# Reordered TensorEngine steps in the attention phase, a new PSUM bank for the fourth output tile, and filler matmuls that keep the array warm

A Trainium2 kernel in raw Bass, reviewed for correctness before it was run.

## The reference

~~~python
import numpy as np
import jax
import jax.numpy as jnp
def _softmax(x, axis=-1):
    return jax.nn.softmax(x, axis=axis)
def _gelu(x):
    return jax.nn.gelu(x, approximate=True)
def _silu(x):
    return jax.nn.silu(x)
def _sigmoid(x):
    return jax.nn.sigmoid(x)
def _layernorm(x, axis=-1, eps=1e-05):
    m = jnp.mean(x, axis=axis, keepdims=True)
    v = jnp.var(x, axis=axis, keepdims=True)
    return (x - m) / jnp.sqrt(v + eps)
def _scatter_add(tgt, idx, src, axis=0):
    return tgt.at[idx].add(src)
def _segment_sum(src, seg, n):
    return jax.ops.segment_sum(src, seg, n)
kernel_name = 'mk_flamingo_gated_d1_seqx_r2_5f55a1'
def setup_inputs(seed: int=0):
    np.random.seed(seed)
    _w = jnp.asarray
    def _rec_inputs():
        import jax
        import jax.numpy as jnp
        _rk = jax.random.key(seed)
        x = -0.000125 + 0.9999 * jax.random.normal(jax.random.fold_in(_rk, 1), (8, 512, 512), jnp.float32)
        _lenS = 512 - jax.random.randint(jax.random.fold_in(_rk, 7), (8,), 0, max(1, 512 // 4) + 1, jnp.int32)
        _lenS2 = 512 - jax.random.randint(jax.random.fold_in(_rk, 8), (8,), 0, max(1, 512 // 4) + 1, jnp.int32)
        _ctx_1024P = jax.random.normal(jax.random.fold_in(_rk, 11), (8, 16, 512), jnp.float32)
        _ctx_1024c = jax.random.dirichlet(jax.random.fold_in(_rk, 511), 0.3 * jnp.ones((16,), jnp.float32), (8, 512))
        _ctx_1024t = jnp.einsum('bsk,bkd->bsd', _ctx_1024c, _ctx_1024P)
        _ctx_1024t = _ctx_1024t * jax.lax.rsqrt(jnp.mean(jnp.square(_ctx_1024t)) + 1e-12) * 0.953939
        ctx_1024 = -1.52775e-05 + 0.999936 * (_ctx_1024t + 0.3 * jax.random.normal(jax.random.fold_in(_rk, 611), (8, 512, 512), jnp.float32))
        _g = jax.random.normal(jax.random.fold_in(_rk, 9001), (2, 1), jnp.float32)
        _g = jnp.sign(_g) * jnp.maximum(jnp.abs(_g), 1.0) + (_g == 0) * 1.0
        g_xattn = _g[0]
        g_ffn = _g[1]
        return (x, ctx_1024, g_xattn, g_ffn)
    x, ctx_1024, g_xattn, g_ffn = _rec_inputs()
    def _L0_xattn_setup():
        import jax, jax.numpy as jnp
        import numpy as np
        N_HEADS = 4
        IN_FEATURES = 512
        def _channel_attention(qm, km, vm, scale):
            b, n, c = qm.shape
            d = c // N_HEADS
            qh = qm.reshape(b, n, N_HEADS, d).transpose(0, 2, 3, 1)
            kh = km.reshape(b, n, N_HEADS, d).transpose(0, 2, 3, 1)
            vh = vm.reshape(b, n, N_HEADS, d).transpose(0, 2, 3, 1)
            scores = jnp.einsum('bhdn,bhen->bhde', qh, kh) * scale
            attn = jax.nn.softmax(scores, axis=-1)
            out = jnp.einsum('bhde,bhen->bhdn', attn, vh)
            return out.transpose(0, 3, 1, 2).reshape(b, n, c)
        key = jax.random.key(seed)
        ks = jax.random.split(key, 20)
        B, HW, C = (2, 8192, 512)
        inp = {'q': jax.random.normal(ks[0], (B, HW, C), dtype=jnp.float32), 'k': jax.random.normal(ks[1], (B, HW, C), dtype=jnp.float32), 'v': jax.random.normal(ks[2], (B, HW, C), dtype=jnp.float32)}
        names = ['wqg', 'bqg', 'wkg', 'bkg', 'wvg', 'bvg', 'wql', 'bql', 'wkl', 'bkl', 'wvl', 'bvl', 'wp', 'bp']
        for i, n in enumerate(names):
            inp[n] = jax.random.normal(ks[3 + i], (C,), dtype=jnp.float32)
        return inp
    _L0_xattn_all = _L0_xattn_setup()
    _L0_xattn_in = {k: v for k, v in _L0_xattn_all.items() if k in ('wqg', 'bqg', 'wkg', 'bkg', 'wvg', 'bvg', 'wql', 'bql', 'wkl', 'bkl', 'wvl', 'bvl', 'wp', 'bp')}
    del _L0_xattn_all
    def _L0_ffn_setup():
        import jax, jax.numpy as jnp
        import numpy as np
        QP = 127.0
        MIN_RANGE = 1e-06
        def _ste_round(x):
            return x + jax.lax.stop_gradient(jnp.round(x) - x)
        def _quant_per_tensor(x):
            scale = jnp.maximum(jnp.max(jnp.abs(x)), MIN_RANGE) / QP
            return (_ste_round(x / scale), scale)
        def _qlinear(x2d, w, b):
            xq, sx = _quant_per_tensor(x2d)
            wq, sw = _quant_per_tensor(w)
            out = jnp.matmul(xq, wq.T) + b[None, :]
            return out * (sw * sx)
        key = jax.random.key(seed)
        k = jax.random.split(key, 5)
        B, N, D, H = (8, 512, 512, 2048)
        return {'x': jax.random.normal(k[0], (B, N, D), dtype=jnp.float32), 'w1': jax.random.normal(k[1], (H, D), dtype=jnp.float32) * 0.02, 'b1': jax.random.normal(k[2], (H,), dtype=jnp.float32) * 0.02, 'w2': jax.random.normal(k[3], (D, H), dtype=jnp.float32) * 0.02, 'b2': jax.random.normal(k[4], (D,), dtype=jnp.float32) * 0.02}
    _L0_ffn_all = _L0_ffn_setup()
    _L0_ffn_in = {k: v for k, v in _L0_ffn_all.items() if k in ('w1', 'b1', 'w2', 'b2')}
    del _L0_ffn_all
    return {'x': x, 'ctx_1024': ctx_1024, 'g_xattn': g_xattn, 'g_ffn': g_ffn, 'L0_xattn_wqg': _L0_xattn_in['wqg'], 'L0_xattn_bqg': _L0_xattn_in['bqg'], 'L0_xattn_wkg': _L0_xattn_in['wkg'], 'L0_xattn_bkg': _L0_xattn_in['bkg'], 'L0_xattn_wvg': _L0_xattn_in['wvg'], 'L0_xattn_bvg': _L0_xattn_in['bvg'], 'L0_xattn_wql': _L0_xattn_in['wql'], 'L0_xattn_bql': _L0_xattn_in['bql'], 'L0_xattn_wkl': _L0_xattn_in['wkl'], 'L0_xattn_bkl': _L0_xattn_in['bkl'], 'L0_xattn_wvl': _L0_xattn_in['wvl'], 'L0_xattn_bvl': _L0_xattn_in['bvl'], 'L0_xattn_wp': _L0_xattn_in['wp'], 'L0_xattn_bp': _L0_xattn_in['bp'], 'L0_ffn_w1': _L0_ffn_in['w1'], 'L0_ffn_b1': _L0_ffn_in['b1'], 'L0_ffn_w2': _L0_ffn_in['w2'], 'L0_ffn_b2': _L0_ffn_in['b2']}
def reference(x, ctx_1024, g_xattn, g_ffn, L0_xattn_wqg, L0_xattn_bqg, L0_xattn_wkg, L0_xattn_bkg, L0_xattn_wvg, L0_xattn_bvg, L0_xattn_wql, L0_xattn_bql, L0_xattn_wkl, L0_xattn_bkl, L0_xattn_wvl, L0_xattn_bvl, L0_xattn_wp, L0_xattn_bp, L0_ffn_w1, L0_ffn_b1, L0_ffn_w2, L0_ffn_b2):
    import jax
    import jax.numpy as jnp
    def _L0_xattn_ref(q, k, v, wqg, bqg, wkg, bkg, wvg, bvg, wql, bql, wkl, bkl, wvl, bvl, wp, bp):
        import jax, jax.numpy as jnp
        import numpy as np
        N_HEADS = 4
        IN_FEATURES = 512
        def _channel_attention(qm, km, vm, scale):
            b, n, c = qm.shape
            d = c // N_HEADS
            qh = qm.reshape(b, n, N_HEADS, d).transpose(0, 2, 3, 1)
            kh = km.reshape(b, n, N_HEADS, d).transpose(0, 2, 3, 1)
            vh = vm.reshape(b, n, N_HEADS, d).transpose(0, 2, 3, 1)
            scores = jnp.einsum('bhdn,bhen->bhde', qh, kh) * scale
            attn = jax.nn.softmax(scores, axis=-1)
            out = jnp.einsum('bhde,bhen->bhdn', attn, vh)
            return out.transpose(0, 3, 1, 2).reshape(b, n, c)
        scale = IN_FEATURES ** (-0.5)
        att_global = _channel_attention(q * wqg + bqg, k * wkg + bkg, v * wvg + bvg, scale)
        att_local = _channel_attention(q * wql + bql, k * wkl + bkl, v * wvl + bvl, scale)
        att = att_global + att_local
        return 2.0 * att * wp + bp
    def _L0_ffn_ref(x, w1, b1, w2, b2):
        import jax, jax.numpy as jnp
        import numpy as np
        QP = 127.0
        MIN_RANGE = 1e-06
        def _ste_round(x):
            return x + jax.lax.stop_gradient(jnp.round(x) - x)
        def _quant_per_tensor(x):
            scale = jnp.maximum(jnp.max(jnp.abs(x)), MIN_RANGE) / QP
            return (_ste_round(x / scale), scale)
        def _qlinear(x2d, w, b):
            xq, sx = _quant_per_tensor(x2d)
            wq, sw = _quant_per_tensor(w)
            out = jnp.matmul(xq, wq.T) + b[None, :]
            return out * (sw * sx)
        B, N, D = x.shape
        h = _qlinear(x.reshape(-1, D), w1, b1)
        h = jax.nn.gelu(h, approximate=False)
        o = _qlinear(h, w2, b2)
        return o.reshape(B, N, -1)
    x = x + jnp.tanh(g_xattn[0]) * _L0_xattn_ref(_layernorm(x, axis=-1), ctx_1024, ctx_1024, L0_xattn_wqg, L0_xattn_bqg, L0_xattn_wkg, L0_xattn_bkg, L0_xattn_wvg, L0_xattn_bvg, L0_xattn_wql, L0_xattn_bql, L0_xattn_wkl, L0_xattn_bkl, L0_xattn_wvl, L0_xattn_bvl, L0_xattn_wp, L0_xattn_bp)
    x = x + jnp.tanh(g_ffn[0]) * _L0_ffn_ref(_layernorm(x, axis=-1), L0_ffn_w1, L0_ffn_b1, L0_ffn_w2, L0_ffn_b2)
    return x
_drawn_inputs = setup_inputs
def setup_inputs(seed=0):
    import zlib
    import numpy as np
    out = dict(_drawn_inputs(seed))
    spreads = {}
    factors = {}
    for name, (base, spread) in spreads.items():
        noise = np.random.default_rng([zlib.crc32(name.encode()), seed]).standard_normal(out[name].shape)
        drawn = base * np.exp(spread * noise) if base else spread * noise
        out[name] = jnp.asarray(drawn.astype(out[name].dtype))
    for name, factor in factors.items():
        out[name] = (out[name] * factor).astype(out[name].dtype)
    return out
~~~

## The kernel before

This version passed the check below.

Parts that the change does not touch are left out, as marked.

~~~python
from contextlib import ExitStack
import concourse.bass as bass
from concourse import mybir
P = 128
F32 = mybir.dt.float32
BF16 = mybir.dt.bfloat16
ALU = mybir.AluOpType
ACT = mybir.ActivationFunctionType
AX = mybir.AxisListType
RMAX = bass.bass_isa.ReduceOp.max
EPS = 1e-5
QP = 127.0
MIN_RANGE = 1e-6
MAGIC = 12582912.0
def gated_xattn_ffn(nc, x, ctx, ctxT, gates, cols, bp, b2, wk, bk_blocks, wk_blocks, bq_rows, w1T, w2T, out):
    B, N, D = x.shape
    HID = w1T.shape[1]
    NH = D // P
    NT = N // P
    KH = HID // P
    T = B * NT
    SCALE = float(D) ** -0.5
    PIECES = 8
    PW = NH * HID // PIECES
    SLOTS = 3
    CH = 4
    CW = KH // CH * N
    SPILLED = B - SLOTS
    HEAD = P + 1
# ... lines 30 to 35 left out
    spill = nc.dram_tensor("spilled_hidden", (SPILLED * CH, P, CW), F32, kind="Internal").ap()
    with ExitStack() as es:
        def sb(name, shape, dt):
            return es.enter_context(nc.sbuf_tensor(name, shape, dt))
        def sem(name):
            return es.enter_context(nc.semaphore(name))
        X = sb("X", [P, B, NT, D], F32)
# ... lines 43 to 65 left out
        Z = sb("Z", [P, 2 * NH], F32)
# ... lines 67 to 78 left out
        w1max4, w2max4 = hmax[:, 0:4], hmax[:, 4:8]
        flat = ring[:, :, :].rearrange("p c n -> p (c n)")
        place = [0]
        def cut(n):
            place[0] += n
            assert place[0] <= 2 * CH * CW
            return flat[:, place[0] - n:place[0]]
        k_sb = [cut(NT * NH * HEAD).rearrange("p (i h e) -> p i h e", i=NT, h=NH) for _ in range(2)]
        cT_sb = [cut(NT * D).rearrange("p (h i n) -> p h i n", h=NH, i=NT) for _ in range(2)]
        q_sb = cut(NT * D).rearrange("p (i h d) -> p i h d", i=NT, h=NH)
        sq_sb = cut(NT * D).rearrange("p (i d) -> p i d", i=NT)
        S_sb = cut(2 * D).rearrange("p (j e) -> p j e", e=P)
        E_sb = cut(2 * D).rearrange("p (j e) -> p j e", e=P)
        dg_sb = cut(2 * D).rearrange("p (j e) -> p j e", e=P)
        M0 = cut(D).rearrange("p (h e) -> p h e", h=NH)
        L_sb = cut(2 * P).rearrange("p (g d) -> p g d", g=2)
        ones = cut(P)
        sel = cut(40)
        w_stage = flat[:, 2 * CH * CW:]
        w2f = w2q[:, :].bitcast(F32)
        Tn_sb = w2f[:, 0:1024].rearrange("p (j e) -> p j e", e=P)
        W2o = w2f[:, 1024:2048].rearrange("p (j e) -> p j e", e=P)
        bvb = w2f[:, 2048:3072].rearrange("p (j e) -> p j e", e=P)
        c_sb = w2f[:, 3072:3584]
        M_sb = [M0, w2f[:, 3584:4096].rearrange("p (h e) -> p h e", h=NH)]
        wk_rows = w2f[:, 0:1024].rearrange("p (j e) -> p j e", e=P)
        Rh = mid[:, 0:512]
        wkm = mid[:, 1024:1536]
        ksum = mid[:, 2048:2560].rearrange("p (h e) -> p h e", h=NH)
        bpt = mid[:, 2560:3072]
        xqT = mid[:, :].bitcast(BF16).rearrange("p (s k n) -> p s k n", s=SLOTS, k=NH)
        b2t = mid[:, 0:512]
        hq = w1q[:, :].rearrange("p (c k n) -> p c k n", c=CH, n=N)
        WQ, BQ, WV, BV = \
            [[colv[:, (4 * g + c) * NH:(4 * g + c + 1) * NH] for g in range(2)] for c in range(4)]
        WP = colv[:, 8 * NH:9 * NH]
        B1 = colv[:, 9 * NH:9 * NH + KH]
        PS = es.enter_context(nc.psum_tensor("PS", [P, 8, 512], F32))
        psG = PS[:, 0:2, 0:2 * HEAD].rearrange("p a (h e) -> p a h e", h=2)
        psR = PS[:, 0:2, :].rearrange("p a (h e) -> p (a h) e", e=P)
        psT = PS[:, 2:4, :].rearrange("p a (h e) -> p (a h) e", e=P)
        psK = PS[0:40, 4, :]
        psA = PS[0:8, 4, 0:P]
        psC = PS[:, 4, :]
        def out_bank(b, i):
            return (5, 6, 7, b - (B - 2) if isinstance(b, int) and b >= B - 2 else 5)[i]
        psX = PS[:, 4:6, :].bitcast(BF16).rearrange("p a (k n) -> p (a k) n", n=N)
        cols_in, gates_in, wk_in, bp_in, blocks_in, b2_in = (sem(n) for n in
            ("cols_in", "gates_in", "wk_in", "bp_in", "blocks_in", "b2_in"))
        x_in = [sem(f"x_in{s}") for s in range(2)]
        k_in = [sem(f"k_in{s}") for s in range(2)]
        cT_in = [sem(f"cT_in{s}") for s in range(2)]
        first_in = sem("first_in")
        w1_in = sem("w1_in")
        w2_in = [sem(f"w2_in{n}") for n in range(2)]
        zeroed = sem("zeroed")
        ident_ready = sem("ident_ready")
        consts = sem("consts")
        tanh_ready = sem("tanh_ready")
        setup = sem("setup")
        bn_done, ln_step, ln1_done, pow_done, nmr_done = (sem(n) for n in
            ("bn_done", "ln_step", "ln1_done", "pow_done", "nmr_done"))
        q_done, ks_step, g_done, sk_done, rh_done = (sem(n) for n in
            ("q_done", "ks_step", "g_done", "sk_done", "rh_done"))
        a_step, aT_done, L_done, r_done = (sem(n) for n in ("a_step", "aT_done", "L_done", "r_done"))
        gw_done, s_done, nb_done, exp_done = (sem(n) for n in ("gw_done", "s_done", "nb_done", "exp_done"))
        rz_done, rw_done, dg_done, t_done, tn_done, tl_done = (sem(n) for n in
            ("rz_done", "rw_done", "dg_done", "t_done", "tn_done", "tl_done"))
        m_done, c_done, csb_done, xc_done = (sem(n) for n in ("m_done", "c_done", "csb_done", "xc_done"))
        o_done, x2_done, nm_done, sq_done, mxd_done = (sem(n) for n in
            ("o_done", "x2_done", "nm_done", "sq_done", "mxd_done"))
        fence_done, ve_done, rstd_done = (sem(n) for n in ("fence_done", "ve_done", "rstd_done"))
        w1_step, w1y_done, w1q_done = (sem(n) for n in ("w1_step", "w1y_done", "w1q_done"))
        w1_all, w2_all, x_all, h_all = (sem(n) for n in ("w1_all", "w2_all", "x_all", "h_all"))
        w2_step, w2y_done, w2q_done = (sem(n) for n in ("w2_step", "w2y_done", "w2q_done"))
        xs_step, xs_pow, scales = (sem(n) for n in ("xs_step", "xs_pow", "scales"))
        y_done, xq_done, xT_done, xqT_done = (sem(n) for n in ("y_done", "xq_done", "xT_done", "xqT_done"))
        h_done, gelu_done, hm_done = (sem(n) for n in ("h_done", "gelu_done", "hm_done"))
        spilled = [sem(f"spilled{s}") for s in range(SLOTS)]
        back_in = [[sem(f"back_in{s}_{c}") for c in range(CH)] for s in range(SLOTS)]
        hs_step, hscale = sem("hs_step"), sem("hscale")
        b2_done, xb_done, hy_done, hq_done = (sem(n) for n in ("b2_done", "xb_done", "hy_done", "hq_done"))
        hq_used = [sem(f"hq_used{c}") for c in range(CH - 1)]
        product_done = sem("product_done")
        out_done, stored = sem("out_done"), sem("stored")
        def loads(b, s):
            return (b - s) * 8 + 16
        def squared(b):
            return q_sb.rearrange("p i h d -> p i (h d)") if isinstance(b, int) and b == B - 1 else sq_sb
        def on(b):
            return not isinstance(b, int) or 0 <= b < B
        def wait(eng, semaphore, n):
            if not isinstance(n, int) or n > 0:
                eng.wait_ge(semaphore, n)
# ... lines 173 to 195 left out
        def _(sp):
            def load_x(b, s):
                wait(sp, bn_done, 4 * (b - 1))
                sp.dma_start(X[:, b, :, :], x_v[b]).then_inc(x_in[s], 16)
            def load_k(b, s):
                wait(sp, ks_step, 3 * (b - 1))
                wait(sp, g_done, b - 1)
                sp.dma_start(k_sb[s][:, :, :, 0:P],
                             ctx_v[b].rearrange("p i (h e) -> p i h e", h=NH)).then_inc(k_in[s], 16)
            def load_cT(b, s):
                wait(sp, o_done, 4 * (b - 1))
                sp.dma_start(cT_sb[s], ctxT[b]).then_inc(cT_in[s], 16)
            def load_w2(q):
# ... lines 209 to 218 left out
            sp.wait_ge(zeroed, 3)
            sp.dma_start(Rh[0:8, :], bk_blocks).then_inc(blocks_in, 16)
            sp.dma_start(wkm[32:40, :], wk_blocks).then_inc(blocks_in, 16)
            for g in range(2):
                sp.dma_start(L_sb[32 + NH * g:32 + NH * g + NH, g, :],
                             bq_rows[NH * g:NH * g + NH, :]).then_inc(blocks_in, 16)
            load_x(1, 1)
            load_k(1, 1)
# ... lines 227 to 246 left out
            for g in range(SPILLED):
                for c in range(CH):
                    sp.wait_ge(gelu_done, KH * g + (c + 1) * KH // CH + 4)
                    sp.dma_start(spill[g * CH + c], ring[:, (g % SLOTS) * CH + c, :]).then_inc(spilled[g % SLOTS], 16)
            for p in range(B):
# ... lines 252 to 269 left out
        def _(pool):
            for semaphore in [xqT_done, hm_done, product_done] + spilled + hq_used + [a for c in back_in for a in c]:
                pool.sem_inc(semaphore, 1)
            nc.gpsimd.memset(ident[:, :], 0.0).then_inc(zeroed, 1)
            nc.gpsimd.memset(L_sb[0:40, :, :], 0.0).then_inc(zeroed, 1)
            nc.gpsimd.memset(Rh[0:40, :], 0.0).then_inc(zeroed, 1)
# ... lines 276 to 287 left out
            nc.gpsimd.affine_select(out=ident[:, :], in_=ident[:, :], compare_op=ALU.not_equal, fill=1.0, base=0,
                                    pattern=[[-1, P]], channel_multiplier=1).then_inc(ident_ready, 1)
            def diagonals(b):
                wait(pool, t_done, b)
                pool.wait_ge(rw_done, b + 1)
                nc.gpsimd.tensor_tensor(pfence[:, :], half[:, 0:1], half[:, 0:1], ALU.add).then_inc(fence_done, 1)
# ... lines 294 to 300 left out
            def rstd_x(b):
                pool.wait_ge(ln1_done, 2 * b + 2)
                wait(pool, q_done, 4 * b)
                wait(pool, fence_done, b - 1)
                nc.gpsimd.tensor_tensor(rstd1[:, :], ve1[:, :], half[:, 0:NT], ALU.pow).then_inc(pow_done, 1)
                pool.wait_ge(pow_done, b + 1)
                nc.gpsimd.tensor_tensor(nmr1[:, :], nmean1[:, :], rstd1[:, :], ALU.mult).then_inc(nmr_done, 1)
            def key_sum(b, s):
                pool.wait_ge(k_in[s], loads(b, s))
                wait(pool, sk_done, b)
                k = k_sb[s]
                nc.gpsimd.tensor_tensor(ksum, k[:, 0, :, 0:P], k[:, 1, :, 0:P], ALU.add).then_inc(ks_step, 1)
# ... lines 313 to 333 left out
            pool.wait_ge(consts, 4)
            pool.wait_ge(ident_ready, 1)
            steps(pool, step)
            pool.wait_ge(xs_step, 3)
            nc.gpsimd.partition_all_reduce(XALL, XMAX, P, RMAX).then_inc(x_all, 1)
            pool.wait_ge(x_all, 1)
            nc.gpsimd.tensor_tensor(XROOT, XALL, PHALF, ALU.pow).then_inc(xs_pow, 1)
            pool.wait_ge(w2_step, 5)
            nc.gpsimd.partition_all_reduce(W2ALL, W2MAX, P, RMAX).then_inc(w2_all, 1)
            pool.wait_ge(w2_step, 7)
            pool.wait_ge(mxd_done, B)
            for n, q in enumerate((3, 2, 0, 1)):
                w = w_stage[:, q * CW:(q + 1) * CW]
# ... lines 347 to 350 left out
            pool.wait_ge(hs_step, 1)
            nc.gpsimd.partition_all_reduce(HALL, HMAX, P, RMAX).then_inc(h_all, 1)
            pool.wait_ge(b2_done, 1)
            def position(p, g, s, turn, par):
# ... lines 355 to 359 left out
        def _(act):
# ... lines 361 to 365 left out
            def squares(b):
                if not (isinstance(b, int) and b == B - 1):
                    wait(act, mxd_done, b)
                for i in range(NT):
                    act.wait_ge(nm_done, 4 * b + i + 1)
                    nc.scalar.activation(squared(b)[:, i, :], X[:, b, i, :], ACT.Square,
                                         bias=nmean[:, bass.ds(4 * b + i, 1)],
                                         accum_out=ssq[:, bass.ds(4 * b + i, 1)]).then_inc(sq_done, 1)
            def quantise_w1(q):
                w = w_stage[:, bass.ds(q * PW, PW)]
# ... lines 376 to 378 left out
            def weights_out(b):
                wait(act, c_done, b)
                wait(act, m_done, 4 * b)
                act.wait_ge(t_done, b + 1)
                nc.scalar.activation(Tn_sb[:, 0:NH, :], psT[:, 0:NH, :], ACT.Copy).then_inc(tn_done, 1)
            def local_out(b, s):
                wait(act, o_done, 4 * (b - 1))
                for h in range(NH):
                    nc.scalar.activation(M_sb[s][:, h, :], psT[:, NH + h, :], ACT.Copy,
                                         scale=WV[1][:, h:h + 1]).then_inc(tl_done, 1)
                nc.scalar.activation(Tn_sb[:, NH:, :], psT[:, NH:, :], ACT.Copy).then_inc(tn_done, 1)
            def left_rows(b):
                act.wait_ge(aT_done, b + 1)
                wait(act, r_done, b)
                for g in range(2):
                    nc.scalar.activation(L_sb[0:8, g, :], psA, ACT.Copy, scale=own[0:8, g:g + 1]).then_inc(L_done, 1)
            def normalise(b):
                act.wait_ge(nmr_done, b + 1)
                wait(act, g_done, b)
                for i in range(NT):
                    nc.scalar.activation(q_sb[:, i].rearrange("p h d -> p (h d)"), X[:, b, i, :], ACT.Identity,
                                         scale=rstd1[:, i:i + 1], bias=nmr1[:, i:i + 1]).then_inc(q_done, 1)
            def constant_row(b):
                wait(act, xc_done, 4 * b)
                act.wait_ge(c_done, b + 1)
                nc.scalar.activation(c_sb, psC, ACT.Copy).then_inc(csb_done, 1)
            def exponentials(b):
                wait(act, t_done, b)
                wait(act, rz_done, b)
                act.wait_ge(nb_done, b + 1)
                for j in range(2 * NH):
# ... lines 410 to 431 left out
            def group(g, s, turn, last):
                act.wait_ge(spilled[s], 16 * CH * turn + 1)
                for h in range(KH):
# ... lines 435 to 440 left out
                    nc.scalar.activation(ring[:, s * CH + c, (h % CH) * N:(h % CH + 1) * N], PS[:, h % 4, :], ACT.Gelu,
                                         scale=S1, bias=bias1[:, h:h + 1]).then_inc(gelu_done, 1)
            groups(act, group)
            act.wait_ge(h_done, KH * B)
            act.dma_start(b2t, b2.to_broadcast([P, D])).then_inc(b2_in, 16)
            act.wait_ge(hscale, 1)
            for k in range(KH // CH):
                r = ring[:, (SPILLED % SLOTS) * CH, k * N:(k + 1) * N]
# ... lines 449 to 461 left out
        def _(dve):
            V = nc.vector
            dve.sem_inc(out_done, 2 * NT)
            def statistics(b, s):
# ... lines 466 to 469 left out
                for i in range(NT):
                    if isinstance(b, int) and b == 0 and i == 2:
                        dve.wait_ge(x_in[s], loads(b, s))
                    V.bn_stats(st[:, i, :], X[:, b, i, :]).then_inc(bn_done, 1)
                wait(dve, nmr_done, b)
                dve.wait_ge(bn_done, 4 * b + 4)
                V.tensor_tensor(ln[:, 0], st[:, :, 1], st[:, :, 4], ALU.add).then_inc(ln_step, 1)
                V.tensor_tensor(ln[:, 1], st[:, :, 1], st[:, :, 4], ALU.subtract).then_inc(ln_step, 1)
# ... lines 478 to 484 left out
            def key_rows(b):
                dve.wait_ge(sk_done, b + 1)
                wait(dve, r_done, b)
                V.tensor_tensor(Rh[32:40, :], PS[32:40, 4, :], wkm[32:40, :], ALU.mult).then_inc(rh_done, 1)
            def columns(b):
                dve.wait_ge(g_done, b + 1)
                wait(dve, aT_done, b)
                for g in range(2):
                    V.tensor_tensor(acol[:, NH * g:NH * g + NH].rearrange("p (a h) -> p a h", a=2), psG[:, :, :, P],
# ... lines 494 to 496 left out
            def products(b):
                wait(dve, exp_done, 8 * b)
                for g in range(2):
                    V.tensor_tensor(S_sb[:, NH * g:NH * g + NH, :].rearrange("p (a h) e -> p a h e", a=2),
# ... lines 501 to 512 left out
            def largest_square(b):
                if isinstance(b, int) and b == B - 1:
                    for i in range(NT):
                        dve.wait_ge(sq_done, 4 * b + i + 1)
                        mm = V.tensor_reduce(mxd[:, 4 * b + i:4 * b + i + 1], squared(b)[:, i, :], AX.X, ALU.max)
                    mm.then_inc(mxd_done, 1)
                else:
                    dve.wait_ge(sq_done, 4 * b + 4)
                    V.tensor_reduce(mxd[:, bass.ds(4 * b, 4)], sq_sb, AX.X, ALU.max).then_inc(mxd_done, 1)
                V.tensor_scalar(ssq[:, bass.ds(4 * b, 4)], ssq[:, bass.ds(4 * b, 4)], 1.0 / D, EPS,
                                ALU.mult, ALU.add).then_inc(ve_done, 1)
            def w1_max(chunks):
                dve.wait_ge(w1_in, 16 * NH)
                for k in chunks:
                    V.tensor_reduce(w1max4[:, k:k + 1], w_stage[:, k * HID:(k + 1) * HID], AX.X, ALU.max,
                                    apply_absolute_value=True).then_inc(w1_step, 1)
            def w1_scale():
                dve.wait_ge(w1_step, 4)
# ... lines 531 to 535 left out
            def w2_max(k):
                dve.wait_ge(w2_in[k // 2], 16 * PIECES // 2)
                V.tensor_reduce(w2max4[:, k:k + 1], w_stage[:, k * CW:(k + 1) * CW], AX.X, ALU.max,
                                apply_absolute_value=True).then_inc(w2_step, 1)
            def weights(b):
                dve.wait_ge(exp_done, 8 * b + 8)
                V.reciprocal(rZ[:, :], Z[:, :]).then_inc(rz_done, 1)
                wait(dve, dg_done, 8 * b)
                dve.wait_ge(rz_done, b + 1)
                V.tensor_tensor(rw[:, :], rZ[:, :], wp2[:, :], ALU.mult).then_inc(rw_done, 1)
            def add_product(b, tiles):
                for i in tiles:
                    dve.wait_ge(xc_done, 4 * b + i + 1)
                    dve.wait_ge(o_done, 4 * b + i + 1)
                    V.scalar_tensor_tensor(X[:, b, i, :], PS[:, out_bank(b, i), :], 1.0, X[:, b, i, :], ALU.mult, ALU.add,
                                           accum_out=sums[:, bass.ds(4 * b + i, 1)]).then_inc(x2_done, 1)
                    if isinstance(b, int) and b == B - 1:
                        dve.wait_ge(x2_done, 4 * b + i + 1)
                        V.tensor_scalar(nmean[:, 4 * b + i:4 * b + i + 1], sums[:, 4 * b + i:4 * b + i + 1],
                                        -1.0 / D, None, ALU.mult).then_inc(nm_done, 1)
            def means(b):
                dve.wait_ge(x2_done, 4 * b + 4)
                V.tensor_scalar(nmean[:, bass.ds(4 * b, 4)], sums[:, bass.ds(4 * b, 4)],
                                -1.0 / D, None, ALU.mult).then_inc(nm_done, 4)
            def value_weights(b, s):
                dve.wait_ge(tn_done, 2 * b + 2)
                for h in range(NH):
                    V.scalar_tensor_tensor(M_sb[s][:, h, :], Tn_sb[:, h, :], WV[0][:, h:h + 1], M_sb[s][:, h, :],
                                           ALU.mult, ALU.add).then_inc(m_done, 1)
            def weight_constants():
# ... lines 566 to 578 left out
                V.tensor_scalar(bpt, bpt, tg[:, 0:1], None, ALU.mult)
                dve.wait_ge(ident_ready, 1)
                V.tensor_copy(identb[:, :], ident[:, :]).then_inc(setup, 1)
            def step(b, s):
                if on(b):
# ... lines 584 to 620 left out
            dve.wait_ge(ve_done, B)
            V.reciprocal(sums[:, :], ssq[:, :]).then_inc(xs_step, 1)
            dve.wait_ge(mxd_done, B)
            dve.wait_ge(xs_step, 1)
            V.tensor_tensor(mxd[:, :], mxd[:, :], sums[:, :], ALU.mult).then_inc(xs_step, 1)
            dve.wait_ge(xs_step, 2)
            V.tensor_reduce(XMAX, mxd[:, :], AX.X, ALU.max).then_inc(xs_step, 1)
            dve.wait_ge(xs_pow, 1)
            dve.wait_ge(rstd_done, B)
            V.tensor_scalar(SX, XROOT, MIN_RANGE, 1.0 / QP, ALU.max, ALU.mult).then_inc(xs_step, 1)
            dve.wait_ge(xs_step, 4)
            V.reciprocal(ISX, SX).then_inc(xs_step, 1)
            V.tensor_tensor(S1, SX, SW1, ALU.mult).then_inc(xs_step, 1)
            dve.wait_ge(xs_step, 6)
            V.tensor_scalar(rstd[:, :], rstd[:, :], ISX, None, ALU.mult).then_inc(xs_step, 1)
            V.tensor_scalar(bias1[:, :], B1, S1, None, ALU.mult).then_inc(scales, 1)
            def quantise_x(g, s, turn):
                dve.wait_ge(spilled[s], 16 * CH * turn + 1)
                if s == 2:
                    dve.wait_ge(w2q_done, 2)
                dve.wait_ge(xs_step, 7)
                yt = ring[:, s * CH + 3, :].rearrange("p (i d) -> p i d", i=NT)
                xq = ring[:, s * CH + 2, 0:CW // 2].bitcast(BF16)
# ... lines 644 to 663 left out
            def group_max(g, s, c):
                if isinstance(g, int) and g == B - 1 and c == CH - 1:
                    for k in range(KH // CH):
                        dve.wait_ge(gelu_done, KH * B - KH // CH + k + 1 + 4)
                        V.tensor_reduce(hmax[:, CH * g + c + k:CH * g + c + k + 1],
                                        ring[:, s * CH + c, k * N:(k + 1) * N], AX.X, ALU.max,
                                        apply_absolute_value=True).then_inc(hm_done, 1)
                    return
                dve.wait_ge(gelu_done, KH * g + (c + 1) * KH // CH + 4)
                V.tensor_reduce(hmax[:, bass.ds(CH * g + c, 1)], ring[:, s * CH + c, :], AX.X, ALU.max,
                                apply_absolute_value=True).then_inc(hm_done, 1)
            quantise_x(0, 0, 0)
            evacuate(0, 0)
# ... lines 677 to 689 left out
                if not last:
                    evacuate(g + 1, (s + 1) % SLOTS)
                group_max(g, s, 2)
                group_max(g, s, 3)
            groups(dve, group)
            dve.wait_ge(hm_done, B * CH + KH // CH)
            V.tensor_reduce(HMAX, hmax[:, :], AX.X, ALU.max).then_inc(hs_step, 1)
            dve.wait_ge(h_all, 1)
            V.tensor_scalar(SH, HALL, MIN_RANGE, 1.0 / QP, ALU.max, ALU.mult).then_inc(hs_step, 1)
            dve.wait_ge(hs_step, 2)
            V.reciprocal(ISH, SH).then_inc(hscale, 1)
            V.scalar_tensor_tensor(S2, SH, SW2, tg[:, 1:2], ALU.mult, ALU.mult).then_inc(hs_step, 1)
            def finish(p, g, par):
                dve.wait_ge(xb_done, p + 1)
                for i in range(NT):
                    dve.wait_ge(product_done, NT * p + i + 2)
                    xi = X[:, g, i, :]
                    V.scalar_tensor_tensor(xi, PS[:, par * NT + i, :], S2, xi,
                                           ALU.mult, ALU.add).then_inc(out_done, 1)
            def chunk(p, s, c):
                dve.wait_ge(hy_done, KH * p + (c + 1) * KH // CH)
                if c < CH - 1:
                    dve.wait_ge(hq_used[c], p + 1)
                else:
                    dve.wait_ge(product_done, NT * p + 1)
                V.tensor_scalar(hq[:, c].rearrange("p k n -> p (k n)"), ring[:, s * CH + c, :], MAGIC, None,
                                ALU.subtract).then_inc(hq_done, KH // CH)
            for k in range(KH // CH):
                dve.wait_ge(hy_done, k + 1)
                V.tensor_scalar(hq[:, 0, k], ring[:, (SPILLED % SLOTS) * CH, k * N:(k + 1) * N], MAGIC, None,
                                ALU.subtract).then_inc(hq_done, 1)
            for c in range(1, CH - 1):
                chunk(0, SPILLED % SLOTS, c)
            dve.wait_ge(hs_step, 3)
            dve.wait_ge(b2_in, 16)
            V.tensor_scalar(b2t, b2t, S2, None, ALU.mult).then_inc(b2_done, 1)
            def position(p, g, s, turn, par):
                chunk(p, s, CH - 1)
                if not (isinstance(p, int) and p == B - 1):
                    for c in range(CH - 1):
                        chunk(p + 1, (s + 1) % SLOTS, c)
                finish(p, g, par)
            positions(dve, position)
        @block.tensor
        def _(pe):
            pe.wait_ge(setup, 1)
            pe.wait_ge(blocks_in, 64)
            def gram(b, s):
                pe.wait_ge(k_in[s], loads(b, s))
                wait(pe, s_done, 8 * b)
                pe.wait_ge(q_done, 4 * b + 4)
                for h in range(NH):
                    for i in range(NT):
                        mm = nc.tensor.matmul(psG[:, h // 2, h % 2, :], q_sb[:, i, h, :], k_sb[s][:, i, h, :],
                                              start=(i == 0), stop=(i == NT - 1))
                mm.then_inc(g_done, 1)
            def key_sums(b):
                wait(pe, csb_done, b - 1)
                pe.wait_ge(ks_step, 3 * b + 3)
                nc.tensor.matmul(psK, sel, ksum.rearrange("p h e -> p (h e)"), start=True, stop=True).then_inc(sk_done, 1)
            def normalised(b):
                pe.wait_ge(dg_done, 8 * b + 8)
                wait(pe, tn_done, 2 * b)
                for j in range(2 * NH):
                    mm = nc.tensor.matmul(psT[:, j, :], E_sb[:, j, :], dg_sb[:, j, :], start=True, stop=True)
                mm.then_inc(t_done, 1)
            def turn_columns(b):
                pe.wait_ge(rh_done, b + 1)
                pe.wait_ge(a_step, 3 * b + 3)
                nc.tensor.transpose(psA, acol[:, :], ident[:, :]).then_inc(aT_done, 1)
            def rank_terms(b):
                pe.wait_ge(L_done, 2 * b + 2)
                pe.wait_ge(gw_done, 3 * b + 2)
                for g in range(2):
                    mm = nc.tensor.matmul(PS[:, g, :], L_sb[0:40, g, :], Rh[0:40, :],
                                          start=True, stop=True)
                mm.then_inc(r_done, 1)
            def constant_row(b):
                pe.wait_ge(tn_done, 2 * b + 2)
                for h in range(NH):
                    c = psC[:, h * P:(h + 1) * P]
                    nc.tensor.matmul(c, ones[0:1, :], bpt[0:1, h * P:(h + 1) * P], start=True, stop=False)
                    for g in range(2):
                        mm = nc.tensor.matmul(c, bvb[:, NH * g + h, :], Tn_sb[:, NH * g + h, :],
                                              start=False, stop=(g == 1))
                mm.then_inc(c_done, 1)
            def value_product(b, s, tiles):
                pe.wait_ge(cT_in[s], loads(b, s))
                pe.wait_ge(m_done, 4 * b + 4)
                for i in tiles:
                    if i == 0:
                        wait(pe, x2_done, 4 * b)
                    if i == 3 and out_bank(b, 3) == out_bank(b, 0):
                        pe.wait_ge(x2_done, 4 * b + 1)
                    elif i == 3:
                        pe.wait_ge(s_done, 8 * B)
                    for h in range(NH):
                        mm = nc.tensor.matmul(PS[:, out_bank(b, i), h * P:(h + 1) * P], cT_sb[s][:, h, i, :], M_sb[s][:, h, :],
                                              start=True, stop=True)
                    mm.then_inc(o_done, 1)
            def step(b, s):
                if isinstance(b, int) and b == B - 1:
                    value_product(b - 1, 1 - s, range(NT))
                    normalised(b)
                    constant_row(b)
                    return
                if on(b + 1):
                    gram(b + 1, 1 - s)
                    key_sums(b + 1)
                if on(b + 1):
                    turn_columns(b + 1)
                if on(b - 1):
                    value_product(b - 1, 1 - s, range(1))
                if on(b + 1):
                    rank_terms(b + 1)
                if on(b):
                    normalised(b)
                if on(b - 1):
                    value_product(b - 1, 1 - s, range(1, NT - 1))
                if on(b):
                    constant_row(b)
                if on(b - 1):
                    value_product(b - 1, 1 - s, range(NT - 1, NT))
            steps(pe, step)
            def transposes(g, s):
                pe.wait_ge(xqT_done, g + 1)
                xq = ring[:, s * CH + 2, 0:CW // 2].bitcast(BF16).rearrange("p (i k d) -> p i k d", i=NT, k=NH)
                for i in range(NT):
                    pe.wait_ge(xq_done, 4 * g + i + 1)
                    for k in range(NH):
                        mm = nc.tensor.transpose(psX[:, k, i * P:(i + 1) * P], xq[:, i, k, :], identb[:, :])
                mm.then_inc(xT_done, 1)
            pe.sem_inc(gelu_done, 4)
            w1v = w1q[:, :].rearrange("p (k n) -> p k n", k=NH)
            pe.wait_ge(w1q_done, PIECES)
            transposes(0, 0)
            def group(g, s, turn, last):
                pe.wait_ge(xqT_done, g + 2)
                for h in range(KH):
                    if h == 3 * KH // 4 and not last:
                        transposes(g + 1, (s + 1) % SLOTS)
                    pe.wait_ge(gelu_done, KH * g + h + 1)
                    for k in range(NH):
                        mm = nc.tensor.matmul(PS[:, h % 4, :], w1v[:, k, h * P:(h + 1) * P], xqT[:, s, k, :],
                                              start=(k == 0), stop=(k == NH - 1))
                    mm.then_inc(h_done, 1)
            groups(pe, group)
            w2v = w2q[:, :].rearrange("p (k n) -> p k n", k=KH)
            pe.wait_ge(w2q_done, 4)
            pe.wait_ge(gelu_done, KH * B + 4)
            def position(p, g, s, turn, par):
                pe.wait_ge(out_done, NT * (p + 1))
                for c in range(CH):
                    pairs = [(k, i) for k in range(KH // CH) for i in range(NT)]
                    if c == CH - 1:
                        pairs = [(k, i) for i in range(NT) for k in range(KH // CH)]
                    for k, i in pairs:
                        kk = c * (KH // CH) + k
                        if i == 0:
                            pe.wait_ge(hq_done, KH * p + kk + 1)
                        mm = nc.tensor.matmul(PS[:, par * NT + i, :], hq[:, c, k, i * P:(i + 1) * P], w2v[:, kk, :],
                                              start=(kk == 0), stop=(kk == KH - 1))
                        if kk == KH - 1:
                            mm.then_inc(product_done, 1)
                    if c < CH - 1:
                        mm.then_inc(hq_used[c], 1)
            positions(pe, position)
_OUT = ((8, 512, 512), "float32")
def kernel(**inputs):
    import numpy as np
    import concourse.bacc as bacc
    from concourse import mybir as mb
    from concourse.bass_utils import run_bass_kernel_spmd as run
    v = {n: np.asarray(a) for n, a in inputs.items()}
    B, N, D = v["x"].shape
    NH = D // P
    def vec(n):
        return v["L0_xattn_" + n]
    def col(a):
        return a.reshape(-1, P).T
    def blocks(a, c):
        m = np.zeros((2 * NH, NH, P), np.float32)
        for g, w in enumerate((a, c)):
            for h in range(NH):
                m[NH * g + h, h, :] = w.reshape(NH, P)[h]
        return m.reshape(2 * NH, D)
    arrays = {
        "x": v["x"],
        "ctx": v["ctx_1024"],
        "ctxT": v["ctx_1024"].reshape(B, P, N // P, NH, P).transpose(0, 4, 3, 2, 1),
        "gates": np.concatenate([v["g_xattn"], v["g_ffn"]]).reshape(1, 2),
        "cols": np.concatenate([col(vec(n)) for n in ("wqg", "bqg", "wvg", "bvg", "wql", "bql", "wvl", "bvl", "wp")]
                               + [col(v["L0_ffn_b1"])], axis=1),
        "bp": vec("bp").reshape(1, D),
        "b2": v["L0_ffn_b2"].reshape(1, D),
# ... lines 885 to 893 left out
    args = [nc.dram_tensor(n, a.shape, mb.dt.from_np(a.dtype), kind="ExternalInput").ap() for n, a in arrays.items()]
    args.append(nc.dram_tensor("out_0", _OUT[0], mb.dt.from_np(np.dtype(_OUT[1])), kind="ExternalOutput").ap())
# ... lines 896 to 899 left out
~~~

## The change

The change shortens the TensorEngine's critical path in the per-batch attention loop. `normalised(b)` is issued before the next batch's rank-term work, and the fourth tile of the value product goes to PSUM bank 2 once the normalised weights have been copied out, so it no longer shares bank 5 with tile 0. The set-up waits move to `turn_columns(0)`, which lets the first Gram product start earlier. Short bursts of identity matmuls into a scratch region of bank 6 fill the stretches where the TensorEngine waits for other engines, so that its clock stays up.

~~~diff
--- before.py
+++ after.py
@@ -120,9 +120,9 @@
         psK = PS[0:40, 4, :]
         psA = PS[0:8, 4, 0:P]
         psC = PS[:, 4, :]
         def out_bank(b, i):
-            return (5, 6, 7, b - (B - 2) if isinstance(b, int) and b >= B - 2 else 5)[i]
+            return (5, 6, 7, b - (B - 2) if isinstance(b, int) and b >= B - 2 else 2)[i]
         psX = PS[:, 4:6, :].bitcast(BF16).rearrange("p a (k n) -> p (a k) n", n=N)
         cols_in, gates_in, wk_in, bp_in, blocks_in, b2_in = (sem(n) for n in
             ("cols_in", "gates_in", "wk_in", "bp_in", "blocks_in", "b2_in"))
         x_in = [sem(f"x_in{s}") for s in range(2)]
@@ -731,10 +731,20 @@
                 finish(p, g, par)
             positions(dve, position)
         @block.tensor
         def _(pe):
-            pe.wait_ge(setup, 1)
-            pe.wait_ge(blocks_in, 64)
+            def keep_warm(n):
+                for _ in range(n):
+                    nc.tensor.matmul(PS[:, 6, 0:P], ident[:, :], ident[:, :], start=True, stop=True)
+            pe.wait_ge(ident_ready, 1)
+            keep_warm(8)
+            pe.wait_ge(bn_done, 4)
+            keep_warm(4)
+            pe.wait_ge(pow_done, 1)
+            keep_warm(4)
+            for i in range(NT - 1):
+                pe.wait_ge(q_done, i + 1)
+                keep_warm(3)
             def gram(b, s):
                 pe.wait_ge(k_in[s], loads(b, s))
                 wait(pe, s_done, 8 * b)
                 pe.wait_ge(q_done, 4 * b + 4)
@@ -749,12 +759,16 @@
                 nc.tensor.matmul(psK, sel, ksum.rearrange("p h e -> p (h e)"), start=True, stop=True).then_inc(sk_done, 1)
             def normalised(b):
                 pe.wait_ge(dg_done, 8 * b + 8)
                 wait(pe, tn_done, 2 * b)
+                wait(pe, x2_done, 4 * (b - 1))
                 for j in range(2 * NH):
                     mm = nc.tensor.matmul(psT[:, j, :], E_sb[:, j, :], dg_sb[:, j, :], start=True, stop=True)
                 mm.then_inc(t_done, 1)
             def turn_columns(b):
+                if isinstance(b, int) and b == 0:
+                    pe.wait_ge(setup, 1)
+                    pe.wait_ge(blocks_in, 64)
                 pe.wait_ge(rh_done, b + 1)
                 pe.wait_ge(a_step, 3 * b + 3)
                 nc.tensor.transpose(psA, acol[:, :], ident[:, :]).then_inc(aT_done, 1)
             def rank_terms(b):
@@ -778,10 +792,10 @@
                 pe.wait_ge(m_done, 4 * b + 4)
                 for i in tiles:
                     if i == 0:
                         wait(pe, x2_done, 4 * b)
-                    if i == 3 and out_bank(b, 3) == out_bank(b, 0):
-                        pe.wait_ge(x2_done, 4 * b + 1)
+                    if i == 3 and out_bank(b, 3) == 2:
+                        pe.wait_ge(tn_done, 2 * (b + 1) + 1)
                     elif i == 3:
                         pe.wait_ge(s_done, 8 * B)
                     for h in range(NH):
                         mm = nc.tensor.matmul(PS[:, out_bank(b, i), h * P:(h + 1) * P], cT_sb[s][:, h, i, :], M_sb[s][:, h, :],
@@ -795,22 +809,20 @@
                     return
                 if on(b + 1):
                     gram(b + 1, 1 - s)
                     key_sums(b + 1)
+                if on(b):
+                    normalised(b)
                 if on(b + 1):
                     turn_columns(b + 1)
                 if on(b - 1):
                     value_product(b - 1, 1 - s, range(1))
                 if on(b + 1):
                     rank_terms(b + 1)
-                if on(b):
-                    normalised(b)
                 if on(b - 1):
-                    value_product(b - 1, 1 - s, range(1, NT - 1))
+                    value_product(b - 1, 1 - s, range(1, NT))
                 if on(b):
                     constant_row(b)
-                if on(b - 1):
-                    value_product(b - 1, 1 - s, range(NT - 1, NT))
             steps(pe, step)
             def transposes(g, s):
                 pe.wait_ge(xqT_done, g + 1)
                 xq = ring[:, s * CH + 2, 0:CW // 2].bitcast(BF16).rearrange("p (i k d) -> p i k d", i=NT, k=NH)
@@ -820,8 +832,19 @@
                         mm = nc.tensor.transpose(psX[:, k, i * P:(i + 1) * P], xq[:, i, k, :], identb[:, :])
                 mm.then_inc(xT_done, 1)
             pe.sem_inc(gelu_done, 4)
             w1v = w1q[:, :].rearrange("p (k n) -> p k n", k=NH)
+            for i in range(NT):
+                pe.wait_ge(sq_done, NT * (B - 1) + i + 1)
+                keep_warm(3)
+            pe.wait_ge(mxd_done, B)
+            keep_warm(4)
+            pe.wait_ge(xs_step, 3)
+            keep_warm(4)
+            pe.wait_ge(x_all, 1)
+            keep_warm(4)
+            pe.wait_ge(xs_step, 7)
+            keep_warm(3)
             pe.wait_ge(w1q_done, PIECES)
             transposes(0, 0)
             def group(g, s, turn, last):
                 pe.wait_ge(xqT_done, g + 2)
@@ -835,9 +858,18 @@
                     mm.then_inc(h_done, 1)
             groups(pe, group)
             w2v = w2q[:, :].rearrange("p (k n) -> p k n", k=KH)
             pe.wait_ge(w2q_done, 4)
-            pe.wait_ge(gelu_done, KH * B + 4)
+            for k in range(KH // CH):
+                pe.wait_ge(gelu_done, KH * B + k + 1)
+                keep_warm(2)
+            for n in range(KH // CH):
+                pe.wait_ge(hm_done, B * CH + n + 1)
+                keep_warm(2)
+            pe.wait_ge(h_all, 1)
+            keep_warm(4)
+            pe.wait_ge(hscale, 1)
+            keep_warm(3)
             def position(p, g, s, turn, par):
                 pe.wait_ge(out_done, NT * (p + 1))
                 for c in range(CH):
                     pairs = [(k, i) for k in range(KH // CH) for i in range(NT)]
~~~

## The check

The check is the build for the chip, then a run in the instruction-level simulator with its race detector on. The run must end, and the outputs must be finite and agree with the reference within bounds. The ways it can end:

A. it passes
B. a data race: two accesses to the same memory (SBUF, PSUM or DRAM) that nothing orders, a PSUM bank conflict among them
C. a semaphore race: a wait that different increments can meet, or an increment or clear that is not ordered with a wait and can change what the wait sees
D. deadlock or hang: instructions wait on each other for ever, whether the build finds the cycle, the simulator stops, or the run times out
E. NaN or inf turns up in an output or on the way
F. wrong values: finite, but they differ from the reference by more than the check allows
G. a read of memory that was never written or still holds another tile's data, or an access out of bounds
H. the build refuses the kernel: no space, an operand or instruction that the hardware rules do not allow, or a check of the builder such as low-precision accumulation
I. the chip stops the program with an error

## The review, before the run

**Bank 2 as output of tile 3.** The previous contents are `psT[:, 0:NH, :]`, which only ACT's `weights_out` reads. `value_product(b-1)` at `i == 3` waits `tn_done >= 2*b+1`, which is the increment of `weights_out(b)`. `local_out` reads only bank 3. DVE reads tile 3 in `add_product(b-1)`. The next writer, `normalised(b+1)`, has the new `wait(pe, x2_done, 4 * (b - 1))`, which evaluates to 4*b and covers all four tiles of b-1. Batches B-2 and B-1 still use banks 0 and 1 behind `s_done >= 8*B`. Safe.

**PE order and deadlock.** Tile 3 used to follow `constant_row(b)`, which needs `tn_done >= 2b+2`. ACT therefore reaches `weights_out(b)` without needing tile 3, and the new wait closes no cycle. The new `x2_done` wait is weaker than the one tile 0 of b-1 already had ahead of `normalised(b)`. Moving `normalised(b)` ahead of `rank_terms(b+1)` requires that DVE run `weights(b)` before anything waiting on `r_done` of b+1. It also requires that ACT finish `exponentials(b)` before `left_rows(b+1)`. Those step bodies are not shown. DVE's step opens with `if on(b):`, which fits `weights(b)` coming first. Some risk remains.

**Bank 4.** `rank_terms(b+1)` waits `L_done`, so `psA` has been read before `constant_row(b)` writes `psC`. Unchanged.

**Set-up waits moved.** `gram(0)` needs `q_done >= 4`, and `key_sums(0)` needs `ks_step >= 3`. Both follow Pool work issued after `pool.wait_ge(consts, 4)`, which probably covers the constant column of `k_sb` and `sel`. PE first reads `bpt`, `L_sb` and `Rh` after `turn_columns(0)`.

**First filler phase.** `ident` is read after `ident_ready`. Bank 6 has no earlier user, and its next writer is PE itself. Safe.

**Last filler phase.** `gelu_done` tops out at KH*B+4, and the loop waits KH*B+1 to KH*B+4. `hm_done` tops out at B*CH+4, and the waits match. `h_all` and `hscale` need nothing that PE issues later. Bank 6 has no live reader there. Safe.

**Middle filler phase, the least trustworthy place.** After `steps(pe, step)` the code runs:

`pe.wait_ge(sq_done, NT * (B - 1) + i + 1)` then `keep_warm(3)`, which writes `PS[:, 6, 0:P]`.

With B = 8, `out_bank(7, 1)` is 6, so tile 1 of the last batch's value product sits in bank 6. DVE reads it in `add_product(B-1, ...)` as `PS[:, out_bank(b, i), :]`.

For i = 0 the wait is `sq_done >= 29`. ACT posts that after squaring tile 0, which waits only `nm_done >= 29`. In the last batch DVE posts `nm_done` per tile, inside the loop: the tile 0 `scalar_tensor_tensor`, the tile 0 `nmean`, then the tile 1 `scalar_tensor_tensor`. So `nm_done = 29` comes before DVE's read of bank 6.

Nothing else in the visible code holds PE back. It has no `x2_done >= 30` wait, and the last tile's `s_done` wait does not concern this read. The read itself waits for `xc_done >= 30`, so it may start later still.

The first three fillers are therefore unordered with DVE's read of columns 0 to 127 of bank 6. If they land first, tile 1 gets identity values in place of the attention product. If they overlap, it is a PE write against a VectorE read on one bank, which the Trainium skill's PSUM page lists as a collision error.

From i = 1 on, `sq_done >= 30` implies that tile 1 was consumed, so only the first burst is exposed. A wait on `x2_done >= 4*(B-1)+2` before it, or a bank already drained such as 5, would close it.

**Numerics and build.** The fillers are legal fp32 128x128 matmuls within one bank, and nothing reads their results on purpose.

Chances: A 6%, B 82%, C 2%, D 5%, E 1%, F 2%, G 1%, H 1%, I 0%.

Forecast: B

## The result

The version failed with a data race.

~~~text
PsumBankConflict: PSUM bank conflict (core 0): PE WRITE(PS) and the earlier DVE READ(PS) both use PSUM bank 6, partitions 0-31, and nothing orders them: the earlier instruction is DVE instruction #409 and engine PE is only synchronized with DVE instructions through #408. Two engines may not access one 2048-byte PSUM bank within the same 32-partition quadrant at the same time, reads included and whether or not their bytes overlap (here partitions 0-127 on DVE and 0-127 on PE): the bank is one single-ported RAM per partition and the hardware does not arbitrate. On trn2 the NEFF runs to completion and NRT reports TRAINIUM_NC_ERROR_TYPE_PSUM_COLLISION (NRT_EXEC_COMPLETED_WITH_ERR, code 1004), a colliding read can return corrupted data and a colliding Activation or DVE write is mostly dropped; measured for every pairing of a PE write, an Activation read or write and a DVE read or write in one block, clean across quadrants and across banks. Order the two with a semaphore wait, or put them on different banks. (neuron-cc's scheduler fences such pairs, in a pass concourse does not run; Tile serializes the accesses to each PSUM bank.)
Prior Instruction I-2196 : DVE TensorScalarPtr wait:S[o_done]>=30 out=[dt.float32@X_set+14848:[[16384, 128], [1, 512]], dt.float32@sums_set+29:[[32, 128], [1, 1]]] in=[dt.float32@PS_set+3072:[[4096, 128], [1, 512]], 1, dt.float32@X_set+14848:[[16384, 128], [1, 512]]] op0=AluOpType.mult reverse0=False op1=AluOpType.add reverse1=False apply_transpose=False is_tensor_scalar_addr=False is_scalar_tensor_tensor=True is_tensor_tensor_scan=False negate_second_output=False  update:S[x2_done]++1
Current Instruction I-3533 :  PE Matmult wait:S[sq_done]>=29 out=[dt.float32@PS_set+3072:[[4096, 128], [1, 128]]] in=[dt.float32@ident_set:[[128, 128], [1, 128]], dt.float32@ident_set:[[128, 128], [1, 128]]] start_tensor_calc=True stop_tensor_calc=True tile_size=(128, 128) tile_position=(0, 0) 
~~~

## The repair

A later version passed the same check. Against the failing version:

~~~diff
--- before.py
+++ after.py
@@ -726,21 +726,21 @@
             def position(p, g, s, turn, par):
                 chunk(p, s, CH - 1)
                 if not (isinstance(p, int) and p == B - 1):
                     for c in range(CH - 1):
                         chunk(p + 1, (s + 1) % SLOTS, c)
                 finish(p, g, par)
             positions(dve, position)
         @block.tensor
         def _(pe):
-            def keep_warm(n):
+            def keep_warm(n, bank=2):
                 for _ in range(n):
-                    nc.tensor.matmul(PS[:, 6, 0:P], ident[:, :], ident[:, :], start=True, stop=True)
+                    nc.tensor.matmul(PS[:, bank, 0:P], ident[:, :], ident[:, :], start=True, stop=True)
             pe.wait_ge(ident_ready, 1)
             keep_warm(8)
             pe.wait_ge(bn_done, 4)
             keep_warm(4)
             pe.wait_ge(pow_done, 1)
             keep_warm(4)
             for i in range(NT - 1):
                 pe.wait_ge(q_done, i + 1)
                 keep_warm(3)
@@ -855,26 +855,26 @@
                     for k in range(NH):
                         mm = nc.tensor.matmul(PS[:, h % 4, :], w1v[:, k, h * P:(h + 1) * P], xqT[:, s, k, :],
                                               start=(k == 0), stop=(k == NH - 1))
                     mm.then_inc(h_done, 1)
             groups(pe, group)
             w2v = w2q[:, :].rearrange("p (k n) -> p k n", k=KH)
             pe.wait_ge(w2q_done, 4)
             for k in range(KH // CH):
                 pe.wait_ge(gelu_done, KH * B + k + 1)
-                keep_warm(2)
+                keep_warm(2, 6)
             for n in range(KH // CH):
                 pe.wait_ge(hm_done, B * CH + n + 1)
-                keep_warm(2)
+                keep_warm(2, 6)
             pe.wait_ge(h_all, 1)
-            keep_warm(4)
+            keep_warm(4, 6)
             pe.wait_ge(hscale, 1)
-            keep_warm(3)
+            keep_warm(3, 6)
             def position(p, g, s, turn, par):
                 pe.wait_ge(out_done, NT * (p + 1))
                 for c in range(CH):
                     pairs = [(k, i) for k in range(KH // CH) for i in range(NT)]
                     if c == CH - 1:
                         pairs = [(k, i) for i in range(NT) for k in range(KH // CH)]
                     for k, i in pairs:
                         kk = c * (KH // CH) + k
                         if i == 0:
~~~

## Which parts matter

Each of these was run through the same check:

- only the part of the repair at lines 735 to 737 (from `def keep_warm(n):`) of the failing version: failed with a data race ("PsumBankConflict: PSUM bank conflict (core 0): Activation READ(PS) and the earlier PE WRITE(PS) both use PSUM bank 2, partitions 0-31, and nothing orders them: the earlier instruction is PE instruction #1144 and engine Activation is only synchronized with PE instructions through #1136. Two engines may not access one 2048-byte PSUM bank within the same 32-partition quadrant at the same time, reads included and whether or not their bytes overlap (here partitions 0-127 on PE and 0-127 on Activation): the bank is one single-ported RAM per partition and the h")

## Why

**The fault.** With B = 8 and NT = 4, the last batch is b = 7. `out_bank(7, 1)` is 6, so tile 1 of that batch's value product lies in PSUM bank 6. DVE reads it there in `add_product`, as `PS[:, out_bank(b, i), :]`.

After `steps(pe, step)` the PE runs `pe.wait_ge(sq_done, NT * (B - 1) + i + 1)` and `keep_warm(3)`. The filler writes `PS[:, 6, 0:P]`. At i = 0 the wait is for 29.

ACT posts the 29th `sq_done` after squaring tile 0, and for that it waits `nm_done` 29. For the last batch `add_product` runs tile by tile: tile 0's addition, tile 0's `nmean`, then tile 1's addition. The chain from `sq_done` 29 therefore reaches back to tile 0's `nmean` and stops just short of tile 1's read of bank 6.

The message matches:
- The DVE output `X_set+14848` is 7·2048 + 512, which is batch 7, tile 1.
- `sums_set+29` is 4·7 + 1.
- `PS_set+3072` is 6·512, which is bank 6.
- The PE instruction waits `S[sq_done]>=29`.
- PE is ordered with DVE through #408 and the read is #409, one instruction too far.

Only the burst at i = 0 is exposed. `sq_done` 30 implies `nm_done` 30, and DVE waits `x2_done` 30 before posting that.

**The repair.** The default `bank=2` moves the middle phase to bank 2. Before it, `constant_row(7)` has made PE wait `tn_done` 16, so ACT has copied out `psT[:, 0:NH, :]`. The last two batches put tile 3 in banks 0 and 1. No open reader of bank 2 is left in the printed code, and the next writer is PE itself. This removes the overlap rather than hiding it.

**The part that ran alone.** With the new default only, the last phase also wrote bank 2, and the check reported ACT's read of bank 2 against a PE write. There ACT's Gelu reads `PS[:, h % 4, :]`, and h = 14 of the last group is in bank 2.

`gelu_done` starts at 4, so the waits for KH·B + 1 and KH·B + 2 (129 and 130) prove 125 and 126 Gelus. The one for h = 14 is the 127th. The bursts at k = 0 and k = 1 are not ordered with it, and could also overwrite its product.

If only matmuls are numbered there, the numbers fit: #1136 ends h = 14, four matmuls for h = 15 reach #1140, and two bursts of two reach #1144.

So the `6` in the `gelu_done` loop is needed with that default. Bank 6 is free by then. The other three `6` arguments come after the wait for `gelu_done` 132. By the code all Gelus have read their banks there, so bank 2 should serve too; that was not run.

**What has no part in it.** The reordered `normalised(b)`, tile 3 in bank 2, the moved set-up waits and the first filler phase all stay in the version that passed. In the first phase the change of bank makes no difference by the code.

**Smaller repairs, not run.** Bank 2 could be passed only in the middle phase. Alternatively, a wait for `x2_done` of 4·(B−1) + 2 could go before its first burst.

**Not settled.** The message calls the DVE read the earlier access, so in that run the read was recorded before the write. No run shows wrong values.

## On a chip

It can do harm: the Trainium skill's PSUM page says a TensorE write and a VectorE read in one bank and quadrant at the same time raise `PSUM_COLLISION` (status 1004), and that the colliding read mostly returns wrong data. By the code, a filler that ran before the read would also replace columns 0 to 127 of tile 1's product. Whether the two would meet in time on a chip is not shown.

## The review in hindsight

The review named the fault, the line and the letter. The step that decided it was to follow `sq_done >= 29` back through ACT to DVE's order inside `add_product`: "So `nm_done = 29` comes before DVE's read of bank 6." It did not take a semaphore posted in the last batch as proof that the whole batch had been read. It also rightly limited the exposure to the first burst and found bank 6 free in the last phase, which the repair keeps.

One slip did not affect the outcome. It called the new `x2_done` wait "weaker than the one tile 0 of b-1 already had". Both wait for 4·(b−1), so they are equal; in the old order tile 0's wait already stood ahead of `normalised(b)`.

## What to carry to other kernels

A filler matmul is a real PSUM write: for each burst, list every engine that may still read or write its bank and check that the wait before the burst covers the last of those accesses. A wait on a downstream semaphore proves only the steps ordered before that particular count, so follow it back tile by tile. One scratch bank may not be free in every phase; here bank 6 failed in the middle phase and bank 2 failed in the last.
